# A change to a kernel

A Trainium2 kernel in Tile. Each change is traced through the code before it is run; then its result is given, and at the end why.

## The inputs

From the reference program:

~~~python
kernel_name = 'mk_flamingo_gated_d4_seqx_r8_c030b7'
~~~

The reference program's inputs, by name, type and shape:

~~~text
x: float32 [4, 256, 256]
ctx_512: float32 [4, 256, 64]
g_xattn: float32 [4]
g_ffn: float32 [4]
L0_xattn_W_k: float32 [64, 64]
L0_xattn_b_k: float32 [64]
L0_xattn_ln_gamma: float32 [256]
L0_xattn_ln_beta: float32 [256]
L0_ffn_gate_w: float32 [256, 8]
L0_ffn_gate_b: float32 [8]
L0_ffn_expert_w: float32 [8, 256, 256]
L0_ffn_expert_b: float32 [8, 256]
L1_xattn_Wq: float32 [256, 256]
L1_xattn_Wkv_expand: float32 [512, 64]
L1_xattn_Wout: float32 [256, 256]
L1_ffn_w_gate: float32 [1024, 256]
L1_ffn_w_up: float32 [1024, 256]
L1_ffn_w_down: float32 [256, 1024]
L2_xattn_Wq: float32 [64, 64]
L2_xattn_Wk: float32 [64, 64]
L2_xattn_gamma_raw: float32 []
L2_ffn_w12: float32 [8, 256, 256]
L2_ffn_w3: float32 [8, 256, 128]
L2_ffn_router_w: float32 [8, 256]
L2_ffn_expert_bias: float32 [8]
L2_ffn_sw1: float32 [1024, 256]
L2_ffn_sw2: float32 [1024, 256]
L2_ffn_sw3: float32 [256, 1024]
L3_ffn_W_router: float32 [8, 256]
L3_ffn_W_sgate: float32 [1, 256]
L3_ffn_Ws_gate_up: float32 [256, 1408]
L3_ffn_Ws_down: float32 [704, 256]
L3_ffn_We_gate_up: float32 [8, 256, 352]
L3_ffn_We_down: float32 [8, 176, 256]
~~~

## The kernel

This version passes the check below. Parts that the changes do not touch are left out, as marked.

~~~python
from contextlib import ExitStack, contextmanager
import numpy as np
import concourse.bass as bass
import concourse.tile as tile
from concourse import mybir
from concourse._compat import with_exitstack
from concourse.masks import make_identity
F32 = mybir.dt.float32
BF16 = mybir.dt.bfloat16
U32 = mybir.dt.uint32
AF = mybir.ActivationFunctionType
ALU = mybir.AluOpType
# ... lines 13 to 15 left out
P = 128
B, S, D, C = 4, 256, 256, 64
NT = B * S // P
HT = NT // 2
TH = HT * P
KC = D // P
E = 8
# ... lines 23 to 30 left out
ROUND = 12582912.0
# ... lines 32 to 39 left out
CHUNKS2S = [P] * (SH2 // P)
CHUNKS3S = [min(P, SH3 - c) for c in range(0, SH3, P)]
NB = (2 * B * S + E * (P - 1)) // P
@with_exitstack
def flamingo(ctx: ExitStack, tc: tile.TileContext, a: dict, out: bass.AP):
    nc = tc.nc
    const = ctx.enter_context(tc.tile_pool(name="const", bufs=1))
    wpool = ctx.enter_context(tc.tile_pool(name="wpool", bufs=10))
    xtp = ctx.enter_context(tc.tile_pool(name="xtp", bufs=2))
    xnp = ctx.enter_context(tc.tile_pool(name="xnp", bufs=10))
# ... lines 50 to 53 left out
    def psum(stage, singles, doubles):
        with ExitStack() as both:
            for n, bufs in ((1, singles), (2, doubles)):
                if bufs:
                    pools[n] = both.enter_context(
                        tc.tile_pool(name=f"ps{n}_{stage}", bufs=bufs, space=PSUM, reuse_waits="tile")
                    )
            yield
    def bank(dtype=F32):
        return pools[1].tile([P, 512 if dtype == F32 else 1024], dtype, tag="b1", name="b1")
# ... lines 64 to 67 left out
    def sm(shape, name, dtype=F32):
        return small.tile([P, *shape], dtype, tag=name, name=name)
# ... lines 70 to 85 left out
    kv1 = until_l1.enter_context(tc.tile_pool(name="kv1", bufs=1))
# ... lines 87 to 101 left out
    rows = const.tile([P, 2, D], F32, tag="rows", name="rows")
    nc.sync.dma_start(rows[:, 0, :], a["ln_gamma"].partition_broadcast(P))
    nc.sync.dma_start(rows[:, 1, :], a["ln_beta"].partition_broadcast(P))
    gates = const.tile([P, 2, 4], F32, tag="gates", name="gates")
    nc.sync.dma_start(gates[:, 0, :], a["g_xattn"].partition_broadcast(P))
    nc.sync.dma_start(gates[:, 1, :], a["g_ffn"].partition_broadcast(P))
    gam = const.tile([P, 1], F32, tag="gam", name="gam")
    nc.sync.dma_start(gam, a["gamma_raw"].partition_broadcast(P))
    nc.sync.dma_start(cw[:, CW_K1:], a["cw"][:, CW_K1:])
    router = const.tile([P, KC, 3 * E + 1], F32, tag="router", name="router")
    nc.sync.dma_start(router, a["router"])
    rbias = const.tile([P, 2, E], F32, tag="rbias", name="rbias")
    nc.sync.dma_start(rbias[:, 0, :], a["gate_b"].partition_broadcast(P))
    nc.sync.dma_start(rbias[:, 1, :], a["expert_bias"].partition_broadcast(P))
    ebias = const.tile([16, P], F32, tag="ebias", name="ebias")
    nc.sync.dma_start(ebias, a["expert_b"].rearrange("(p f) -> p f", p=16))
    raw = [[weights(a["l1_w0"][j], FF1) for j in range(2)]]
    ws0 = [weights(a["expert_w"][j], KC * 2 * D) for j in range(E // 2)]
    had = const.tile([P, P], F32, tag="had", name="had")
    nc.sync.dma_start(had, a["hadamard"])
    ident = const.tile([P, P], F32, tag="ident", name="ident")
    make_identity(nc, ident)
    ones = const.tile([P, P], F32, tag="ones", name="ones")
    nc.gpsimd.memset(ones, 1.0)
    iota = const.tile([P, E], F32, tag="iota", name="iota")
    nc.gpsimd.iota(iota, [[1, E]], base=0, channel_multiplier=0, allow_small_or_imprecise_dtypes=True)
    neghalf = const.tile([P, HT], F32, tag="neghalf", name="neghalf")
# ... lines 129 to 145 left out
    def normalized(h, mv, rstd, shift):
        tiles = []
        for i in range(HT):
            xn = xnp.tile([P, D], F32, tag="xn", name="xn")
            nc.scalar.activation(
                xn, x[h * HT + i], AF.Identity, bias=shift[:, i : i + 1], scale=rstd[:, i : i + 1]
            )
            tiles.append(xn)
        return tiles
    def layernorm(h):
# ... lines 156 to 164 left out
        tiles = []
        for i in range(HT):
            xn = xnp.tile([P, D], F32, tag="xn", name="xn")
            nc.vector.tensor_scalar(
                xn, x[h * HT + i], mv[:, i, 0:1], rstd[:, i : i + 1], ALU.subtract, ALU.mult
            )
            tiles.append(xn)
        return tiles
    def transposed(tiles):
        xt = xtp.tile([P, KC, TH], F32, tag="xnT", name="xnT")
        for kc in range(KC):
            pt = bank()
            for i, xn in enumerate(tiles):
                nc.tensor.transpose(pt[:, i * P : (i + 1) * P], xn[:, kc * P : (kc + 1) * P], ident)
            evac(xt[:, kc, :], pt)
        return xt
    def project(dst, lhs, rhs):
        for kc in range(KC):
            nc.tensor.matmul(dst, lhs(kc), rhs(kc), start=kc == 0, stop=kc == KC - 1)
    def route(xt, c0, n):
        pl = bank()[:, : HT * n].rearrange("p (t e) -> p t e", e=n)
        for i in range(HT):
            project(
                pl[:, i, :], lambda kc: xt[:, kc, i * P : (i + 1) * P], lambda kc: router[:, kc, c0 : c0 + n]
            )
        return pl
    def in_order(engine=mybir.EngineType.PE):
        return tc.manual_schedule(engines={engine})
    def top2(vals, hot):
        m8 = sm([HT, E], "top_m8")
        i8 = sm([HT, E], "top_i8", U32)
        for i in range(HT):
            nc.vector.max(out=m8[:, i, :], in_=vals[:, i, :])
            nc.vector.max_index(out=i8[:, i, :], in_max=m8[:, i, :], in_values=vals[:, i, :])
        at = sm([HT, 2], "top_at")
        nc.vector.tensor_copy(at, i8[:, :, 0:2])
        io = iota.unsqueeze(1).to_broadcast([P, HT, E])
# ... lines 202 to 208 stand in the diff
            nc.vector.tensor_add(mask[:, :NT, :], hot[:, 0], hot[:, 1])
            pr = bank()[:, : (NT + 1) * E].rearrange("p (t e) -> p t e", e=E)
            for t in (NT, *range(NT)):
                r = (t + 1) % (NT + 1)
                nc.tensor.matmul(
                    pr[:, r:, :], onesb, mask[:, t : t + 1, :].to_broadcast([P, NT + 1 - r, E]),
                    start=t == NT, stop=False, skip_group_check=True,
                )
            nc.tensor.matmul(pr, before, mask, start=False, stop=True, skip_group_check=True)
            nb = self.sm([E], "d_nb")
            nc.vector.tensor_scalar(nb, pr[:, NT, :], 1.0 / P, 0.5 - 0.5 / P, ALU.mult, ALU.add)
            nc.vector.tensor_scalar_add(nb, nb, ROUND)
            nc.vector.tensor_scalar(nb, nb, ROUND, None, ALU.subtract)
            before_e = self.sm([E, E], "d_before")
            nc.vector.tensor_mul(before_e, lower, nb.unsqueeze(1).to_broadcast([P, E, E]))
            first = self.sm([E], "d_first")
            nc.vector.tensor_reduce(first, before_e, AX.X, ALU.add)
            end = self.sm([E], "d_end")
            nc.vector.tensor_add(end, first, nb)
            nc.vector.tensor_scalar_mul(first, first, float(P))
            place = self.sm([NT, E], "d_place")
            nc.vector.tensor_tensor(place, pr[:, :NT, :], first.unsqueeze(1).to_broadcast([P, NT, E]), ALU.add)
            pick = self.sm([2, NT, E], "d_pick")
# ... lines 232 to 239 stand in the diff
                ALU.is_ge,
            )
            of = self.sm([NB], "d_expert")
# ... lines 243 to 249 stand in the diff
        def sm(self, shape, name, dtype=F32):
# ... lines 251 to 275 stand in the diff
                xbT = self.pool.tile([P, KC, P], F32, tag="d_xT", name="d_xT", bufs=3)
                evac(xbT.rearrange("p k t -> p (k t)"), pt)
                state[n] = w, xbT
            def up(n):
                w, xbT = state[n]
                pg = bank()[:, : 2 * ff]
                project(pg, lambda kc: xbT[:, kc, :], lambda kc: w[:, kc * 2 * ff : (kc + 1) * 2 * ff])
                hb = self.pool.tile([P, ff], F32, tag="d_h", name="d_h", bufs=3)
                nc.scalar.activation(hb, pg[:, :ff], AF.Silu)
                nc.vector.tensor_mul(hb, hb, pg[:, ff:])
                state[n] = w, hb
            def turn_round(n):
                w, hb = state[n]
                pt = bank()[:, : parts * P]
                for c in range(parts):
                    nc.tensor.transpose(pt[:hs, c * P : (c + 1) * P], hb[:, c * hs : (c + 1) * hs], ident)
                hbT = self.pool.tile([P, parts * P], F32, tag="d_hT", name="d_hT", bufs=3)
                evac(hbT[:hs], pt[:hs])
                state[n] = w, hbT
            def down(n):
                w, hbT = state.pop(n)
                po = bank()[:, :D]
                for c in range(parts):
                    c0 = KC * 2 * ff + c * D
                    nc.tensor.matmul(
                        po, hbT[:hs, c * P : (c + 1) * P], w[:hs, c0 : c0 + D], start=c == 0, stop=c == parts - 1
# ... lines 302 to 323 stand in the diff
            project(
                pg[side][:hs],
                lambda kc: w[:, (side * KC + kc) * hs : (side * KC + kc + 1) * hs],
# ... lines 327 to 333 stand in the diff
    class Sparse:
        def __init__(self, hid, name, sizes, router, scale, ff, parts):
            self.hid, self.name, self.router, self.scale = hid, name, router, scale
            self.ff, self.parts = ff, parts
# ... lines 338 to 347 stand in the diff
            half = slice(h * HT, (h + 1) * HT)
            self.router(h, xt, self.hot[:, :, half], self.combine[:, half])
        def shared(self, h, xt):
            ws = self.ws
            hT = self.hid.tile([P, SH2 // P, TH], F32, tag="hT", name="hT")
            for j, (w, hs) in enumerate(ws):
                swiglu(hT[:hs, j, :], w, hs, xt)
                yield
            for i in range(HT):
                po = bank()[:, :D]
                for j, (w, hs) in enumerate(ws):
                    nc.tensor.matmul(
                        po, hT[:hs, j, i * P : (i + 1) * P], w[:hs, 4 * hs : 4 * hs + D],
                        start=j == 0, stop=j == len(ws) - 1,
                    )
                add_scaled(h * HT + i, po, self.scale(h, i))
                yield
        def work(self, h, n):
# ... lines 366 to 373 stand in the diff
    graph = const.tile([P, NT, S], F32, tag="graph", name="graph")
    gsim = kv1.tile([P, NT, S], F32, tag="gsim", name="gsim")
    def graph_projections(qkT2):
        for side, c0 in enumerate((CW_Q2, CW_K2)):
            pk = bank()
            for i in range(2):
                nc.tensor.matmul(
# ... lines 381 to 384 left out
    def graph_scores(h, qkT2):
        ps = [bank().rearrange("p (i s) -> p i s", i=2) for _ in range(2)]
# ... lines 387 to 395 left out
    def graph_rounds():
        for t in range(NT):
            left = gsim[:, t, :]
            for k in range(0, TOPK2, 8):
                m8 = sm([8], "g_m8")
                nc.vector.max(out=m8, in_=left)
                if k + 8 < TOPK2:
                    work = kv1.tile([P, S], F32, tag="g_work", name="g_work", bufs=3)
                    nc.vector.match_replace(out=work, in_to_replace=m8, in_values=left, imm_value=LOWEST)
                    left = work
                    yield
            last = (TOPK2 - 1) % 8
            nc.vector.scalar_tensor_tensor(
                graph[:, t, :], gsim[:, t, :], m8[:, last : last + 1], graph[:, t, :], ALU.is_ge, ALU.mult
            )
            yield
    rounds = graph_rounds()
    def graph_rows(n):
        for _ in range(n):
            next(rounds, None)
    def graph_batch(b):
        pt = bank()
# ... lines 418 to 428 left out
    def keys1(j):
        pk = [bank() for _ in range(2)]
# ... lines 431 to 436 left out
        for i in range(2):
            src = pk[i].rearrange("p (h s) -> p h s", h=2)
            if i:
                nc.vector.tensor_scalar(dst[:, :, i, :], src, bk[:, C : C + 1], None, ALU.add)
            else:
                nc.scalar.activation(dst[:, :, i, :], src, AF.Identity, bias=bk[:, C : C + 1])
    def values1(h, it):
        pk = [bank()[:, : H1 * D1] for _ in range(2)]
# ... lines 445 to 454 left out
    wsums = [sm([2], "w_sum") for _ in range(3)]
# ... lines 456 to 461 left out
    def ternary_mean(n):
        pw = bank()[:, :2]
        nc.tensor.matmul(pw, ones, wsums[n], start=True, stop=True)
        m, r = mw[:, n : n + 1], rmw[:, n : n + 1]
        nc.vector.tensor_reduce(m, pw, AX.X, ALU.add)
        nc.vector.tensor_scalar(m, m, 1.0 / (FF1 * D), 1e-5, ALU.mult, ALU.max)
        nc.vector.reciprocal(r, m)
# ... lines 469 to 477 left out
    def choose(pl):
        lg = sm([HT, E], "r_lg")
        nc.vector.tensor_add(lg, pl, rbias[:, 0:1, :].to_broadcast([P, HT, E]))
        hot = sm([2, HT, E], "top_hot")
# ... lines 482 to 490 left out
    with tc.tile_pool(name="l0a", bufs=1) as lp:
# ... lines 492 to 530 left out
        def similarities(h, oT):
            sims = [[bank().rearrange("p (i s) -> p i s", i=2) for _ in range(2)] for _ in range(2)]
# ... lines 533 to 548 left out
        def factors(square):
            ve = sm([HT], "s0_ve")
            nc.vector.tensor_scalar(ve, square, 1.0 / (S * 256.0), 1e-6, ALU.mult, ALU.add)
# ... lines 552 to 554 left out
        def softmax0(pss, rstd, between=lambda: None):
# ... lines 556 to 559 left out
            for i in range(HT):
                nc.vector.scalar_tensor_tensor(
                    sim[:, i, :], pss[i // 2][:, i % 2, :], rstd[:, i : i + 1], rows[:, 1, :], ALU.mult, ALU.add
                )
                if i % 2:
# ... lines 565 to 567 left out
                    for k in (i - 1, i):
                        nc.scalar.activation(
                            sim[:, k, :], sim[:, k, :], AF.Exp, bias=nmax[:, k : k + 1], accum_out=ssum[:, k : k + 1]
# ... lines 571 to 574 left out
        def add0(h, sim, ssum):
            rec = sm([HT], "s0_rec")
            nc.vector.reciprocal(rec, ssum)
            nc.vector.tensor_scalar_mul(rec, rec, gate(0, 0))
            for i in range(HT):
                add_scaled(h * HT + i, sim[:, i, :], rec[:, i : i + 1])
        stats1 = statistics(1)
        eb_parts = tc.dram_tile([3, E * D], BF16, name="eb_parts")
        for n in range(3):
            eb_n = const.tile([16, P], BF16, tag=f"eb_{n}", name=f"eb_{n}")
# ... lines 585 to 588 left out
        eb = const.tile([P, 2 * D], BF16, tag="eb", name="eb")
# ... lines 590 to 599 left out
        weighted = softmax0(pss, rstd, lambda: oT.append(out_of(1, xt)))
# ... lines 601 to 609 left out
        pl = route(xt0, 0, E)
        weighted = softmax0(pss, rstd)
        counts0 = choose(pl)
        add0(1, *weighted)
    l1a = until_l1.enter_context(tc.tile_pool(name="l1a", bufs=2))
    identb = const.tile([P, P], BF16, tag="identb", name="identb")
    nc.vector.tensor_copy(identb, ident)
    onesb = const.tile([P, P], BF16, tag="onesb", name="onesb")
    nc.gpsimd.memset(onesb, 1.0)
    cmask = const.tile([P, 3, P], BF16, tag="cmask", name="cmask")
    nc.gpsimd.memset(cmask, 0.0)
    for blk in (0, 2):
        nc.gpsimd.affine_select(
# ... lines 623 to 632 stand in the diff
    )
    lower = const.tile([P, E, E], F32, tag="lower", name="lower")
    nc.gpsimd.memset(lower, 1.0)
    nc.gpsimd.affine_select(
        out=lower, in_=lower, pattern=[[1, E], [-1, E]], compare_op=ALU.is_ge, fill=0.0, base=-1,
        channel_multiplier=0,
# ... lines 639 to 646 stand in the diff
        pes = [bank() for _ in range(E // 2)]
        for j, pe in enumerate(pes):
            nc.tensor.matmul(
                pe, onesb[32 * j : 32 * j + 3, :], eb[32 * j : 32 * j + 3, :], start=True, stop=False
            )
        means = []
        for j, pe in enumerate(pes):
            for kc in range(KC):
                nc.tensor.matmul(
                    pe, xt[:, kc, i * P : (i + 1) * P], ws0[j][:, kc * 2 * D : (kc + 1) * 2 * D],
                    start=False, stop=kc == KC - 1,
                )
            if j % 2 == 0:
                re = l0f.tile([P, 4, D], F32, tag="re", name="re", bufs=3)
                means.append(re)
            for e in (2 * j, 2 * j + 1):
                nc.scalar.activation(
                    re[:, e % 4, :], pe[:, (e % 2) * D : (e % 2 + 1) * D], AF.Relu, scale=counts[:, i, e : e + 1]
# ... lines 665 to 672 left out
    def add_mean(t):
        add_scaled(t, means.pop(t), gate(1, 0))
    stats1 = statistics(1)
    shared_copies[0] = False
    wq = weights(a["l1_wq"], KC * 4 * P)
    raw += [[weights(a[f"l1_w{n}"][j], FF1) for j in range(2)] for n in (1, 2)]
    means = {}
    def ffn_tile(t, rounds, early=lambda: None):
        parts = dense(t % HT, *((xt0, counts0) if t < HT else (xt1, counts1)))
# ... lines 682 to 687 left out
        means[t] = sum_up(parts)
# ... lines 689 to 695 left out
    nc.scalar.activation(
        graph.rearrange("p t s -> p (t s)"), gsim.rearrange("p t s -> p (t s)"), AF.Sigmoid, scale=1.0 / 16.0
    )
    nc.scalar.activation(gam, gam, AF.Sigmoid)
# ... lines 700 to 703 left out
    pl = route(xt1, 0, E)
    part_of_keys(1)
    chosen = []
    def choose_and_clip():
        chosen.append(choose(pl))
# ... lines 709 to 716 left out
    stats1 = []
    ffn_tile(4, 2)
    ternary_mean(1)
    ternary_scale(1)
    ffn_tile(5, 5, lambda: ternary_clip(1))
    tiles1 = normalized(0, *stats1)
    ternary_round(1)
# ... lines 724 to 732 stand in the diff
            return slice(32 * n, 32 * (n + 1))
        def masked():
            pn = [bank() for _ in range(4)]
            for n in range(4):
                nc.tensor.matmul(
                    pn[n][:, : 3 * P].rearrange("p (a k) -> p a k", a=3)[:, 0::2, :], identb,
                    cmask[:, 0::2, :], start=True, stop=False,
                )
            return pn
        class Maxima:
            def __init__(self, b, xt):
                self.b = b
                tok = slice((b % 2) * S, (b % 2 + 1) * S)
                self.qT = lp.tile([P, 4, S], F32, tag="qT1", name="qT1", bufs=3)
                for j in range(4):
                    pq = bank()[:, :S]
                    project(
                        pq, lambda kc: wq[:, kc * 512 + j * P : kc * 512 + (j + 1) * P],
                        lambda kc: xt[:, kc, tok],
                    )
                    evac(self.qT[:, j, :], pq)
            def score(self, j):
                b, qT = self.b, self.qT
                pn = masked()
                for n in range(4):
                    nc.tensor.matmul(
                        pn[n][:, :P], qT[group(n), j, :P], kT[group(n), j, b * S : b * S + P],
                        start=False, stop=True,
                    )
                for n in range(4):
                    nc.tensor.matmul(
                        pn[n][:, P : 3 * P], qT[group(n), j, P:], kT[group(n), j, b * S : (b + 1) * S],
# ... lines 765 to 773 left out
                if j % 2:
                    m3 = self.m3
                    self.max = lp.tile([P, 2, 4, 2], F32, tag="max1", name="max1")
                    to = [self.max[:, qt].rearrange("p n j -> p j n") for qt in range(2)]
                    nc.vector.tensor_copy(to[0], m3[:, :, :, 0])
                    nc.vector.tensor_tensor(to[1], m3[:, :, :, 1], m3[:, :, :, 2], ALU.min)
            def late(self, j):
                if j % 2 == 0:
                    return
                pt = bank()[:, :S]
# ... lines 784 to 791 left out
        class Sums:
            def __init__(self, b, qT):
                self.b, self.qT = b, qT
                self.att = [lp.tile([P, H1, D1], F32, tag=f"att1_{qt}", name=f"att1_{qt}") for qt in range(2)]
            def score(self, j):
                b, qT = self.b, self.qT
                pn = [bank() for _ in range(4)]
                for n in range(4):
                    nc.tensor.matmul(
                        pn[n][:, : 2 * P], kT[group(n), j, b * S : b * S + P], qT[group(n), j, :],
                        start=True, stop=True, skip_group_check=True,
                    )
                for n in range(4):
                    nc.tensor.matmul(
                        pn[n][:, 2 * P : 3 * P], kT[group(n), j, b * S + P : (b + 1) * S], qT[group(n), j, P:],
# ... lines 807 to 809 left out
                for n in range(4):
                    nc.scalar.activation(self.pT[:, n, :], pn[n][:, : 3 * P], AF.Exp, scale=0.25)
                for blk in (0, 2):
                    diagonal = self.pT[:, :, blk * P : (blk + 1) * P]
                    nc.gpsimd.affine_select(
                        out=diagonal, in_=diagonal, pattern=[[0, 4], [1, P]], compare_op=ALU.is_ge, fill=0.0,
                        base=0, channel_multiplier=-1,
                    )
                return self.pT
            def sum(self, j, pT):
                b = self.b
                if j % 2 == 0:
                    self.acc = bank().rearrange("p (j q) -> p j q", j=2)
                for n in range(4):
                    nc.tensor.matmul(
                        self.acc[group(n), j % 2, :], va[:, 2 * b, 4 * j + n, :], pT[:, n, : 2 * P],
# ... lines 826 to 871 left out
        with ExitStack():
# ... lines 873 to 882 left out
            for n in range(steps + 5):
# ... lines 884 to 908 left out
                if n == 3:
                    tiles = normalized(1, *stats1)
# ... lines 911 to 919 left out
    with tc.tile_pool(name="l1f", bufs=2) as lp:
# ... lines 921 to 926 left out
        class Tile:
            def __init__(self, t, xq, gs, cs):
                self.t, self.xq, self.gs, self.cs = t, xq, gs, cs
# ... lines 930 to 937 left out
            def up(self):
                z = lp.tile([P, FF1], F32, tag="z", name="z", bufs=3)
                for c in range(2):
                    pg = []
# ... lines 942 to 947 left out
                    sil = t512("gs1")
# ... lines 949 to 966 left out
            def transform(self):
# ... lines 968 to 978 left out
                hs = sm([1], "q_hs")
                nc.vector.reciprocal(hs, hm)
                nc.vector.tensor_scalar(hs, hs, self.cs, 128.0, ALU.mult, ALU.mult)
                work = lp.tile([P, FF1], F32, tag="hwork", name="hwork")
# ... lines 983 to 995 left out
            def down(self):
# ... lines 997 to 1003 left out
                add_scaled(self.t, po, self.coef)
        def quantized(h):
            tiles = normalized(h, *statistics(h))
            amax = sm([HT], "q_amax")
            for i in range(HT):
                nc.vector.tensor_reduce(
                    amax[:, i : i + 1], tiles[i], AX.X, ALU.max, apply_absolute_value=True
# ... lines 1011 to 1013 left out
            nc.vector.reciprocal(qs, amax)
            nc.vector.tensor_scalar_mul(qs, qs, 128.0)
            gs = sm([HT], "q_gs")
            nc.vector.tensor_scalar(gs, amax, mw[:, 0:1], 1.0 / 128.0, ALU.mult, ALU.mult)
            cs = sm([HT], "q_cs")
            nc.vector.tensor_scalar(cs, amax, mw[:, 1:2], 1.0 / 4096.0, ALU.mult, ALU.mult)
            out = []
            for i in range(HT):
                q = lp.tile([P, D], BF16, tag="xq", name="xq", bufs=6)
                nc.scalar.activation(tiles[i], tiles[i], AF.Copy, bias=ROUND, scale=qs[:, i : i + 1])
                nc.vector.tensor_scalar(q, tiles[i], ROUND, 127.0, ALU.subtract, ALU.min)
                out.append(Tile(h * HT + i, q, gs[:, i : i + 1], cs[:, i : i + 1]))
            return out
        cg = const.tile([P, 2], F32, tag="cg", name="cg")
        nc.vector.tensor_scalar(cg[:, 1:2], gam, gate(0, 2), 0.5, ALU.mult, ALU.mult)
        nc.vector.tensor_scalar(cg[:, 0:1], gam, -1.0, 1.0, ALU.mult, ALU.add)
        nc.vector.tensor_mul(cg[:, 0:1], cg[:, 0:1], gate(0, 2))
        def mix_graph(t0, n):
# ... lines 1032 to 1042 left out
            nc.gpsimd.tensor_mul(factor, factor, cg[:, 0:1].to_broadcast([P, n]))
            nc.gpsimd.tensor_mul(shift, shift, factor)
            nc.gpsimd.tensor_scalar_add(factor, factor, 1.0)
            for i in range(n):
                xt = x[t0 + i]
                nc.scalar.activation(
                    xt, xt, AF.Identity, bias=shift[:, i : i + 1], scale=factor[:, i : i + 1]
                )
                add_scaled(t0 + i, graph[:, t0 + i, :], cg[:, 1:2])
        with in_order():
            todo = quantized(0)
            for n in range(NT + 4):
# ... lines 1055 to 1061 left out
                ):
                    if 0 <= n - lag < NT:
# ... lines 1064 to 1074 left out
    hid = ctx.enter_context(tc.tile_pool(name="hid", bufs=1))
# ... lines 1076 to 1079 left out
    def empty_queries():
        for b in range(len(qTs), len(qTs) + 2):
            qT = l3q.tile([P, 2, G3, S], F32, tag=f"qT3_{b}", name=f"qT3_{b}")
            nc.gpsimd.memset(qT, 0.0)
            qTs.append(qT)
    def router2(h, xt, hot, combine):
        nc.scalar.activation(combine, route(xt, E, E), AF.Sigmoid)
        sel = sm([HT, E], "r_lg")
        nc.vector.tensor_add(sel, combine, rbias[:, 1:2, :].to_broadcast([P, HT, E]))
        top2(sel, hot)
    in_l2f = ctx.enter_context(ExitStack())
    l2f = in_l2f.enter_context(tc.tile_pool(name="l2f", bufs=2))
    ffn2 = Sparse(hid, "ffn2", CHUNKS2S, router2, lambda h, i: gate(1, 2), RT2, 1)
    ffn2.choose(0, ffn2.turn(0, first2))
    ffn2.work(0, 2)
# ... lines 1095 to 1101 stand in the diff
    nc.vector.tensor_scalar_add(den, den, 1e-9)
    nc.vector.reciprocal(den, den)
    nc.vector.tensor_scalar_mul(den, den, gate(1, 2))
# ... lines 1105 to 1111 stand in the diff
    def group(k):
        return slice(32 * k, 32 * (k + 1))
    class Maxima:
        def __init__(self, b, xt):
            self.b = b
            self.units = [(ah, qt, g0) for ah in range(2) for qt in range(2) for g0 in (0, 2)]
            self.qT = qTs[b]
            self.max = l3q.tile([P, 2, 2, 4, G3], F32, tag="max3", name="max3", bufs=2)
            tok = slice((b % 2) * S, (b % 2 + 1) * S)
            for g in range(G3):
                for k in range(4):
                    f = 32 * k + D3 * g
                    nc.sync.dma_start(self.qT[32 * k : 32 * k + D3, :, g, :], xt[f : f + D3, :, tok])
        def score(self, u, k, pn, half):
            ah, qt, g0 = self.units[u]
            nc.tensor.matmul(
                pn[:, half * S : (half + 1) * S], self.qT[group(k), ah, g0 + half, qt * P : (qt + 1) * P],
                kT[group(k), ah, self.b * S : (self.b + 1) * S], start=True, stop=True,
# ... lines 1130 to 1136 left out
        def late(self, u):
            ah, qt, g0 = self.units[u]
            if qt and g0:
                pt = bank()[:, :S]
# ... lines 1141 to 1148 left out
    class Sums:
        def __init__(self, b, qT):
            self.b, self.qT = b, qT
            self.units = [(ah, g0, kt) for ah in range(2) for g0 in (0, 2) for kt in range(2)]
            self.att = [l3a.tile([P, H3, D3], F32, tag=f"att3_{qt}", name=f"att3_{qt}") for qt in range(2)]
            self.pT = {}
        def score(self, u, k, pn):
            ah, g0, kt = self.units[u]
            c = self.b * S + kt * P
            nc.tensor.matmul(
                pn, kT[group(k), ah, c : c + P], self.qT[group(k), ah, g0 : g0 + 2, :], start=True, stop=True
            )
        def reduce(self, u, k, pn):
            if u not in self.pT:
                self.pT[u] = l3a.tile([P, 4, 2 * S], F32, tag="pT3", name="pT3", bufs=3)
            nc.scalar.activation(self.pT[u][:, k, :], pn, AF.Exp, scale=D3**-0.5)
        def sum(self, u):
            ah, g0, kt = self.units[u]
            if kt == 0:
                self.acc = bank()
            pT = self.pT.pop(u)
            for k in range(4):
                nc.tensor.matmul(
                    self.acc[group(k), :], va[:, 2 * self.b + kt, 4 * ah + k, :], pT[:, k, :],
# ... lines 1173 to 1177 left out
        def late(self, u):
# ... lines 1179 to 1181 left out
            pt = bank()
# ... lines 1183 to 1188 left out
            nc.vector.reciprocal(rec, ov[:, :, :, :, D3 : D3 + 1])
            nc.vector.tensor_scalar_mul(rec, rec, gate(0, 3))
            for qt in range(2):
                to = self.att[qt].rearrange("p (a k g) d -> p a k g d", a=2, k=4)[:, ah, :, g0 : g0 + 2, :]
                nc.vector.tensor_mul(to, ov[:, qt, :, :, :D3], rec[:, qt].to_broadcast([P, 4, 2, D3]))
# ... lines 1194 to 1197 left out
    def matmul_set(m, mk, s, sk, u):
        ms, ss = {k: bank() for k in mk}, {k: bank() for k in sk}
# ... lines 1200 to 1204 left out
            m.score(u, k, ms[k], 1)
        for k in mk:
            m.reduce(u, k, ms[k])
        for k in sk:
            s.reduce(u, k, ss[k])
    def router3(h, xt, hot, combine):
        pl = route(xt, 2 * E, E + 1)
        nmax = sm([HT], "r_max")
# ... lines 1213 to 1219 stand in the diff
        nc.vector.tensor_reduce(den, combine, AX.X, ALU.add)
        nc.vector.reciprocal(den, den)
        nc.vector.tensor_mul(combine, combine, den.unsqueeze(2).to_broadcast([P, HT, E]))
        top2(combine, hot)
    def scale3(h, i):
        return sgate[:, h * HT + i : h * HT + i + 1]
    STEPS = 8 * (B + 1)
    ws3 = []
    def attention():
        mx, sums, after, behind = Maxima(0, xt3[0]), None, [], []
        for n in range(STEPS + 1):
# ... lines 1231 to 1234 left out
            if not last:
                mixed = mx is not None and sums is not None
                matmul_set(
                    mx, () if mx is None else (0, 1) if mixed else range(4),
                    sums, () if sums is None else (2, 3) if mixed else range(4), u,
# ... lines 1240 to 1249 left out
            if mx is not None:
                behind.append(lambda m=mx, u=u: m.late(u))
            if sums is not None:
                after.append(lambda s=sums, u=u: s.sum(u))
                behind.append(lambda s=sums, u=u: s.late(u))
            if u == 3 and b + 1 < B:
                if b % 2:
                    xt3[0] = transposed(normalized((b + 1) // 2, *statistics((b + 1) // 2)))
                following = Maxima(b + 1, xt3[0])
            yield n
    xt3 = [None]
# ... lines 1261 to 1280 stand in the diff
    l3a = in_l3a.enter_context(tc.tile_pool(name="l3a", bufs=2))
    va = l3a.tile([P, NT, KV3, 32], F32, tag="va3", name="va3", bufs=1)
    nc.sync.dma_start(va, a["l3_v"])
    empty_queries()
    sgate = hid.tile([P, NT], F32, tag="sgate", name="sgate")
    ffn3 = None
    for n in attended:
# ... lines 1288 to 1293 stand in the diff
            ffn3.choose(0, xt3[0])
# ... lines 1295 to 1313 stand in the diff
            pass
    for t in range(NT):
        nc.sync.dma_start(out[t // 2, (t % 2) * P : (t % 2 + 1) * P, :], x[t])
def _kc(w):
    n = w.shape[1]
    return w.reshape(KC, P, n).transpose(1, 0, 2).reshape(P, KC * n)
def _chunks(up_gate, down, sizes):
# ... lines 1321 to 1323 left out
    for j, hs in enumerate(sizes):
        out[j, :, : 2 * hs] = _kc(gate[:, c : c + hs])
        out[j, :, 2 * hs : 4 * hs] = _kc(up[:, c : c + hs])
        out[j, :hs, 4 * hs : 4 * hs + D] = down[c : c + hs]
        c += hs
    return out
def _blocks(up, down):
    n = up.shape[2]
    out = np.zeros((E, P, KC * n + down.shape[1] * D), np.float32)
    out[:, :, : KC * n] = up.reshape(E, KC, P, n).transpose(0, 2, 1, 3).reshape(E, P, KC * n)
    out[:, : down.shape[2], KC * n :] = down.transpose(0, 2, 1, 3).reshape(E, down.shape[2], -1)
    return out.reshape(E * P, -1)
def _layout(i):
# ... lines 1337 to 1344 left out
    for h in range(H1):
        rows = slice(h * D1, (h + 1) * D1)
        k0 = 32 * h
        cw[:, CW_K1 + k0 : CW_K1 + k0 + D1] = wkv[rows].T
        wq1[:, k0 : k0 + D1] = wq[rows].T
# ... lines 1350 to 1356 left out
    while had.shape[0] < P:
        had = np.block([[had, had], [had, -had]])
# ... lines 1359 to 1367 left out
    ew = i["L0_ffn_expert_w"].reshape(E // 2, 2, KC, P, D).transpose(0, 3, 2, 1, 4)
    a = {
# ... lines 1370 to 1377 left out
        "router": router.reshape(KC, P, -1).transpose(1, 0, 2),
# ... lines 1379 to 1382 left out
        "expert_w": ew.reshape(E // 2, P, KC * 2 * D),
# ... lines 1384 to 1386 left out
        "l1_w0": i["L1_ffn_w_gate"].T.reshape(KC, P, FF1),
        "l1_w1": i["L1_ffn_w_up"].T.reshape(KC, P, FF1),
        "l1_w2": i["L1_ffn_w_down"].T.reshape(2, 4, P, D).transpose(0, 2, 1, 3).reshape(2, P, FF1),
        "l3_kT": kT.reshape(2, P, B * S).transpose(1, 0, 2),
        "l3_v": va.reshape(NT, P, KV3, 32).transpose(1, 0, 2, 3),
        "ffn2_s": _chunks((i["L2_ffn_sw1"].T, i["L2_ffn_sw2"].T), i["L2_ffn_sw3"].T, CHUNKS2S),
        "ffn2_r": _blocks(w12.transpose(0, 2, 1), w3.transpose(0, 2, 1).reshape(E, 1, RT2, D)),
        "ffn3_s": _chunks((sgu[:, :SH3], sgu[:, SH3:]), i["L3_ffn_Ws_down"], CHUNKS3S),
# ... lines 1395 to 1397 left out
def kernel(**inputs):
    import concourse.bacc as bacc
    from concourse.bass_utils import run_bass_kernel_spmd
# ... lines 1401 to 1411 left out
~~~

## The check

Each version is built for the chip and then run in the instruction-level simulator with its race detector on. The run must end, and the outputs must be finite and agree with the reference within bounds. A version can fail by a data race, a semaphore race, a deadlock, NaN or inf, wrong values, a read of memory that it has not written, or a refusal by the build. The simulator fills memory that was never written with NaN and refuses most reads of bytes that still belong to an earlier tile. Tile gives a tile its slot at its first write; tiles of one tag take their slots in the order in which the code first writes them, while other ready work may be reordered; a deadlock over slots is found when the kernel is built. The race detector takes semaphore waits and drains, with what follows from them, as order. Queue order serves between TensorE's matmuls and transposes, except in the row-tile case below; on another engine it does not order a compute instruction's write after an earlier compute instruction's read, whatever the distance. It also counts as data races, when nothing orders them, two engines on one PSUM bank and 32-partition quadrant, reads included; two matmuls from different row tiles of one tiling mode into one bank and quadrant; and two Pool instructions in which different Q7 cores both read or both write the same 16 partitions, the cores being counted from each operand's start partition. A wait on an engine's compute instruction covers its earlier compute instructions. Most reads of SBUF or PSUM bytes last written under another tensor's name are refused, padding included.

## Change 1, to the kernel above

~~~diff
--- before.py
+++ after.py
@@ -202,7 +202,7 @@
         for n in range(2):
             nc.vector.tensor_tensor(hot[:, n], io, at[:, :, n : n + 1].to_broadcast([P, HT, E]), ALU.is_equal)
     class Dispatch:
-        def __init__(self, name, pool, hot, combine):
+        def __init__(self, name, pool, hot, combine, ff, parts):
             self.name, self.pool = name, pool
             mask = self.sm([NT + 1, E], "d_mask", BF16)
             nc.gpsimd.memset(mask[:, NT, :], 0.0)
@@ -232,8 +232,13 @@
             nc.vector.tensor_mul(pick, hot, place.unsqueeze(1).to_broadcast([P, 2, NT, E]))
             at = self.sm([2, NT], "d_at")
             nc.vector.tensor_reduce(at, pick, AX.X, ALU.add)
-            self.at = self.sm([2, NT], "d_row", U32)
-            nc.vector.tensor_copy(self.at, at)
+            at = at.rearrange("p n t -> p (n t)")
+            blk = self.sm([2 * NT], "d_blk")
+            nc.vector.tensor_scalar(blk, at, 1.0 / P, 0.5 / P - 0.5, ALU.mult, ALU.add)
+            nc.vector.tensor_scalar_add(blk, blk, ROUND)
+            nc.vector.tensor_scalar(blk, blk, ROUND, None, ALU.subtract)
+            spot = self.sm([2 * NT], "d_spot")
+            nc.vector.scalar_tensor_tensor(spot, blk, -float(P), at, ALU.mult, ALU.add)
             ended = self.sm([NB, E], "d_ended")
             nc.vector.tensor_tensor(
                 ended, block.unsqueeze(2).to_broadcast([P, NB, E]), end.unsqueeze(1).to_broadcast([P, NB, E]),
@@ -243,7 +248,28 @@
             nc.vector.tensor_reduce(of, ended, AX.X, ALU.add)
             nc.vector.tensor_scalar(of, of, float(E - 1), float(P), ALU.min, ALU.mult)
             self.of = self.sm([NB], "d_of", U32)
-            nc.vector.tensor_scalar(self.of, of, part, None, ALU.add)
+            nc.vector.tensor_copy(self.of, of)
+            width = KC * 2 * ff + parts * D
+            self.spots = []
+            for h in range(2):
+                w = pool.tile([P, width], F32, tag="d_w", name="d_w", bufs=6)
+                hot_spot = w.bitcast(BF16)[:, : NT * P].rearrange("p (i c) -> p i c", c=P)
+                nc.vector.tensor_tensor(
+                    hot_spot, spot[:, h * NT : (h + 1) * NT].unsqueeze(2).to_broadcast([P, NT, P]),
+                    column.unsqueeze(1).to_broadcast([P, NT, P]), ALU.is_equal,
+                )
+                self.spots.append(hot_spot)
+            w = pool.tile([P, width], F32, tag="d_w", name="d_w", bufs=6).bitcast(BF16)
+            in_block = w[:, : 2 * NT * NB].rearrange("p (i c) -> p i c", c=NB)
+            nc.vector.tensor_tensor(
+                in_block, blk.unsqueeze(2).to_broadcast([P, 2 * NT, NB]),
+                block.unsqueeze(1).to_broadcast([P, 2 * NT, NB]), ALU.is_equal,
+            )
+            self.pairs = w[:, 2 * NT * NB : 8 * NT * NB].rearrange("p (i v c) -> p i v c", v=3, c=NB)
+            nc.vector.tensor_tensor(
+                self.pairs, in_block.unsqueeze(2).to_broadcast([P, 2 * NT, 3, NB]),
+                pair.unsqueeze(3).to_broadcast([P, 2 * NT, 3, NB]), ALU.mult,
+            )
             nc.vector.tensor_mul(pick, hot, combine.unsqueeze(1).to_broadcast([P, 2, NT, E]))
             self.coef = self.sm([2, NT], "d_coef")
             nc.vector.tensor_reduce(self.coef, pick, AX.X, ALU.add)
@@ -251,25 +277,38 @@
             return self.pool.tile([P, *shape], dtype, tag=name, name=name, bufs=1)
         def indices(self, ap):
             return bass.IndirectOffsetOnAxis(ap=ap, axis=0)
-        def send(self, tiles):
-            for t, xn in enumerate(tiles):
-                for n in range(2):
-                    sent = nc.gpsimd.indirect_dma_start(
-                        out=rows_in, out_offset=self.indices(self.at[:, n, t : t + 1]), in_=xn, in_offset=None
-                    )
-                    if t + n:
-                        tc.declare_no_dep(sent.ins, group=self.name, reason="all pairs have rows of their own")
-                    tc.add_to_no_dep_group(self.name, sent.ins)
+        def invert(self):
+            pr = bank()[:, : 3 * NB]
+            for i in range(2 * NT):
+                nc.tensor.matmul(
+                    pr, self.spots[i // NT][:, i % NT, :], self.pairs[:, i].rearrange("p v c -> p (v c)"),
+                    start=i == 0, stop=i == 2 * NT - 1,
+                )
+            pr = pr.rearrange("p (v c) -> p v c", v=3)
+            tok = self.sm([NB], "d_tok")
+            nc.vector.tensor_copy(tok, pr[:, 1])
+            nc.vector.scalar_tensor_tensor(tok, pr[:, 0], float(P), tok, ALU.mult, ALU.add)
+            self.token = self.sm([NB], "d_token", U32)
+            nc.vector.tensor_copy(self.token, tok)
+            none = self.sm([NB], "d_none")
+            nc.vector.scalar_tensor_tensor(none, pr[:, 2], 0.0, unread, ALU.is_equal, ALU.mult)
+            nc.vector.scalar_tensor_tensor(tok, pr[:, 2], float(NT * P), tok, ALU.mult, ALU.add)
+            self.to = self.sm([NB], "d_to", U32)
+            nc.vector.tensor_add(self.to, tok, none)
         def experts(self, src, ff, parts):
             hs = ff // parts
             state = {}
             def load(n):
                 w = self.pool.tile([P, KC * 2 * ff + parts * D], F32, tag="d_w", name="d_w", bufs=6)
+                first = nc.values_load(
+                    self.of[0:1, n : n + 1], engines=[mybir.EngineType.SP], min_val=0, max_val=(E - 1) * P,
+                    skip_runtime_bounds_check_because="the number of experts is clamped to E - 1 above",
+                )
+                nc.sync.dma_start(w, src[bass.ds(first, P), :])
+                xb = self.pool.tile([P, D], F32, tag="d_x", name="d_x", bufs=5)
                 nc.gpsimd.indirect_dma_start(
-                    out=w, out_offset=None, in_=src, in_offset=self.indices(self.of[:, n : n + 1])
-                )
-                xb = self.pool.tile([P, D], F32, tag="d_x", name="d_x", bufs=5)
-                nc.sync.dma_start(xb, rows_in[n * P : (n + 1) * P, :])
+                    out=xb, out_offset=None, in_=rows_in, in_offset=self.indices(self.token[:, n : n + 1])
+                )
                 pt = bank()[:, :D]
                 for kc in range(KC):
                     nc.tensor.transpose(pt[:, kc * P : (kc + 1) * P], xb[:, kc * P : (kc + 1) * P], ident)
@@ -302,22 +341,27 @@
                     )
                 y = self.pool.tile([P, D], F32, tag="d_y", name="d_y", bufs=4)
                 evac(y, po)
-                nc.sync.dma_start(rows_out[n * P : (n + 1) * P, :], y)
+                sent = nc.gpsimd.indirect_dma_start(
+                    out=rows_out, out_offset=self.indices(self.to[:, n : n + 1]), in_=y, in_offset=None
+                )
+                if n:
+                    tc.declare_no_dep(sent.ins, group=self.name, reason="all pairs have rows of their own")
+                tc.add_to_no_dep_group(self.name, sent.ins)
             for step in range(NB + 3):
                 for lag, piece in enumerate((load, up, turn_round, down)):
                     if 0 <= step - lag < NB:
                         piece(step - lag)
         def collect(self):
+            rows = rows_out[: 3 * NT * P].rearrange("(n t p) d -> n t p d", t=NT, p=P)
             for t in range(NT):
+                y = self.pool.tile([P, 2, D], F32, tag="d_yt", name="d_yt", bufs=4)
+                nc.sync.dma_start(y, rows[1:, t].rearrange("n p d -> p n d"))
                 for n in range(2):
-                    y = self.pool.tile([P, D], F32, tag="d_yt", name="d_yt", bufs=8)
-                    nc.gpsimd.indirect_dma_start(
-                        out=y, out_offset=None, in_=rows_out, in_offset=self.indices(self.at[:, n, t : t + 1])
-                    )
-                    add_scaled(t, y, self.coef[:, n, t : t + 1])
+                    add_scaled(t, y[:, n], self.coef[:, n, t : t + 1])
                 yield
     def add_scaled(t, val, scale):
         nc.vector.scalar_tensor_tensor(x[t], val, scale, x[t], ALU.mult, ALU.add)
+    by_exp = [False]
     def swiglu(dst, w, hs, xt):
         pg = [bank(), bank()]
         for side in range(2):
@@ -327,7 +371,13 @@
                 lambda kc: xt[:, kc, :],
             )
         sil = t512("sil")
-        nc.scalar.activation(sil[:hs, :], pg[0][:hs], AF.Silu)
+        if by_exp[0]:
+            nc.scalar.activation(sil[:hs, :], pg[0][:hs], AF.Exp, scale=-1.0)
+            nc.vector.tensor_scalar_add(sil[:hs, :], sil[:hs, :], 1.0)
+            nc.vector.reciprocal(sil[:hs, :], sil[:hs, :])
+            nc.vector.tensor_mul(sil[:hs, :], pg[0][:hs], sil[:hs, :])
+        else:
+            nc.scalar.activation(sil[:hs, :], pg[0][:hs], AF.Silu)
         nc.vector.tensor_mul(dst, pg[1][:hs], sil[:hs, :])
     def shared_weights(name, sizes):
         return [(weights(a[name + "_s"][j, :, : 4 * hs + D], 4 * hs + D), hs) for j, hs in enumerate(sizes)]
@@ -338,10 +388,12 @@
             self.ws = shared_weights(name, sizes)
             self.hot = hid.tile([P, 2, NT, E], F32, tag="hot", name="hot")
             self.combine = hid.tile([P, NT, E], F32, tag="combine", name="combine")
-            self.xns, self.pieces = [], []
+            self.pieces = []
         def turn(self, h, tiles):
             xt = transposed(tiles)
-            self.xns += tiles
+            for i, xn in enumerate(tiles):
+                t = h * HT + i
+                nc.sync.dma_start(rows_in[t * P : (t + 1) * P, :], xn)
             self.pieces.append(self.shared(h, xt))
             return xt
         def choose(self, h, xt):
@@ -366,8 +418,10 @@
             for _ in range(n):
                 next(self.pieces[h])
         def dispatch(self, pool):
-            self.disp = Dispatch(self.name, pool, self.hot, self.combine)
-            self.disp.send(self.xns)
+            self.disp = Dispatch(self.name, pool, self.hot, self.combine, self.ff, self.parts)
+        def left(self):
+            for h in range(2):
+                yield from self.pieces[h]
         def experts(self):
             self.disp.experts(a[self.name + "_r"], self.ff, self.parts)
     until_l1.enter_context(in_order())
@@ -623,10 +677,18 @@
             out=cmask[:, blk, :], in_=cmask[:, blk, :], pattern=[[-1, P]], compare_op=ALU.is_ge, fill=NEG,
             base=0, channel_multiplier=1,
         )
-    rows_in = tc.dram_tile([NB * P, D], F32, name="rows_in")
-    rows_out = tc.dram_tile([NB * P, D], F32, name="rows_out")
-    zero = const.tile([P, D], F32, tag="zero", name="zero")
-    nc.gpsimd.memset(zero, 0.0)
+    rows_in = tc.dram_tile([NT * P, D], F32, name="rows_in")
+    rows_out = tc.dram_tile([(3 * NT + NB) * P, D], F32, name="rows_out")
+    column = const.tile([P, P], F32, tag="column", name="column")
+    nc.gpsimd.iota(column, [[1, P]], base=0, channel_multiplier=0, allow_small_or_imprecise_dtypes=True)
+    pair = const.tile([P, 2 * NT, 3], BF16, tag="pair", name="pair")
+    for i, (pattern, base, step) in enumerate(
+        (([[0, 2], [1, NT]], 0, 0), ([[0, 2], [0, NT]], 0, 1), ([[1, 2], [0, NT]], 1, 0))
+    ):
+        nc.gpsimd.iota(
+            pair[:, :, i].rearrange("p (n t) -> p n t", n=2), pattern, base=base, channel_multiplier=step,
+            allow_small_or_imprecise_dtypes=True,
+        )
     before = const.tile([P, P], BF16, tag="before", name="before")
     nc.gpsimd.affine_select(
         out=before, in_=onesb, pattern=[[1, P]], compare_op=ALU.is_ge, fill=0.0, base=-1, channel_multiplier=-1
@@ -639,8 +701,8 @@
     )
     block = const.tile([P, NB], F32, tag="block", name="block")
     nc.gpsimd.iota(block, [[1, NB]], base=0, channel_multiplier=0, allow_small_or_imprecise_dtypes=True)
-    part = const.tile([P, 1], F32, tag="part", name="part")
-    nc.gpsimd.iota(part, [[1, 1]], base=0, channel_multiplier=1, allow_small_or_imprecise_dtypes=True)
+    unread = const.tile([P, NB], F32, tag="unread", name="unread")
+    nc.gpsimd.iota(unread, [[P, NB]], base=3 * NT * P, channel_multiplier=1, allow_small_or_imprecise_dtypes=True)
     in_l0f = until_l1.enter_context(ExitStack())
     l0f = in_l0f.enter_context(tc.tile_pool(name="l0f", bufs=2))
     def dense(i, xt, counts):
@@ -724,9 +786,6 @@
     with ExitStack():
         lp = l1a
         wo = weights(a["l1_wo"], KC * D)
-        nc.sync.dma_start(
-            rows_in.rearrange("(n p) d -> p n d", p=P), zero.unsqueeze(1).to_broadcast([P, NB, D])
-        )
         def row(n):
             return slice(32 * n + D1, 32 * n + D1 + 1)
         def group(n):
@@ -1095,7 +1154,9 @@
     ffn2.choose(1, ffn2.turn(1, normalized(1, *statistics(1))))
     ffn2.work(0, 1)
     ffn2.dispatch(l2f)
-    ffn2.work(0, len(CHUNKS2S) + HT - 3)
+    ffn2.work(0, 2)
+    ffn2.disp.invert()
+    ffn2.work(0, 3)
     den = sm([NT], "r_den2")
     coef = ffn2.disp.coef
     nc.vector.tensor_add(den, coef[:, 0], coef[:, 1])
@@ -1105,7 +1166,6 @@
     nc.vector.tensor_mul(coef, coef, den.unsqueeze(1).to_broadcast([P, 2, NT]))
     nc.sync.dma_start(kT, a["l3_kT"])
     empty_queries()
-    ffn2.work(1, 1)
     ffn2.experts()
     def row(k):
         return slice(32 * k + D3, 32 * k + D3 + 1)
@@ -1213,7 +1273,9 @@
         nc.vector.tensor_reduce(nmax, pl[:, :, :E], AX.X, ALU.max, negate=True)
         nc.vector.tensor_tensor(combine, pl[:, :, :E], nmax.unsqueeze(2).to_broadcast([P, HT, E]), ALU.add)
         sg = sgate[:, h * HT : (h + 1) * HT]
-        nc.scalar.activation(sg, pl[:, :, E], AF.Sigmoid)
+        nc.scalar.activation(sg, pl[:, :, E], AF.Exp, scale=-1.0)
+        nc.vector.tensor_scalar_add(sg, sg, 1.0)
+        nc.vector.reciprocal(sg, sg)
         nc.vector.tensor_scalar_mul(sg, sg, gate(1, 3))
         nc.scalar.activation(combine, combine, AF.Exp)
         den = sm([HT], "r_den")
@@ -1261,20 +1323,17 @@
     attended = attention()
     with in_order(mybir.EngineType.DVE):
         back = ffn2.disp.collect()
-        for n, _ in enumerate(ffn2.pieces[1]):
-            if n < HT:
+        for n, _ in enumerate(ffn2.left()):
+            if 2 < n < 11:
                 next(back)
-            if n == HT - 1:
+            if n == 6:
                 ready = statistics(0)
-            if n == HT:
+            if n == 7:
                 tiles = normalized(0, *ready)
-            if n == HT + 1:
+            if n == 8:
                 xt3[0] = transposed(tiles)
-            if n > HT:
-                next(back, None)
-            if n > HT + 1:
-                for _ in range(2 if n % 2 else 1):
-                    next(attended)
+            if n > 8:
+                next(attended)
         for _ in back:
             pass
     in_l2f.close()
@@ -1288,6 +1347,7 @@
         if n == 8 * B - 5:
             ffn3 = Sparse(hid, "ffn3", CHUNKS3S, router3, scale3, RT3, 2)
             first3 = normalized(0, *statistics(0))
+            by_exp[0] = True
         if n == 8 * B:
             xt3[0] = ffn3.turn(0, first3)
         if n == 8 * B + 1:
@@ -1295,19 +1355,21 @@
         if n in (8 * B + 3, 8 * B + 5):
             ffn3.work(0, 1)
     in_l3a.close()
+    by_exp[0] = False
     l3f = ctx.enter_context(tc.tile_pool(name="l3f", bufs=2))
     ffn3.work(0, 2)
     ffn3.choose(1, ffn3.turn(1, normalized(1, *statistics(1))))
     ffn3.work(0, 1)
     ffn3.dispatch(l3f)
-    ffn3.work(0, len(CHUNKS3S) + HT - 5)
+    ffn3.work(0, 2)
+    ffn3.disp.invert()
     nc.vector.tensor_scalar_mul(ffn3.disp.coef, ffn3.disp.coef, gate(1, 3))
-    ffn3.work(1, 3)
+    ffn3.work(0, 2)
     ffn3.experts()
     with in_order(mybir.EngineType.DVE):
         back, done = ffn3.disp.collect(), 0
-        for n, _ in enumerate(ffn3.pieces[1]):
-            while done < min(NT, (7 * n + 5) // 5):
+        for n, _ in enumerate(ffn3.left()):
+            while done < min(NT, n - 2):
                 next(back)
                 done += 1
         for _ in back:
~~~

### Trace

1. The diff, hunk by hunk.
- `Dispatch.__init__` gains `ff, parts`.
- `self.at` goes. `blk`, `spot`, two `hot_spot` views and one `in_block`/`pairs` view come, the views in three tiles of tag `d_w`.
- `self.of` loses `part`.
- `send` becomes `invert`: one bank, 16 matmuls, `token` and `to`.
- `load` reads a register on SP, loads `w` by a plain DMA and gathers `xb` through `token`.
- `down` scatters `y` through `to`; `collect` uses plain loads of `[P, 2, D]`.
- `by_exp` switches Silu to Exp arithmetic.
- `turn` stores `xn` to `rows_in`; `left` chains the pieces.
- `rows_in` and `rows_out` change size; `column`, `pair`, `unread` replace `zero` and `part`; the zero fill goes.
- The ffn2 and ffn3 schedules and the router3 sigmoid change.

2. Constants. `NT` = 8, `HT` = 4, `NB` = (2048 + 1016)//128 = 23. `rows_out` has (24 + 23)·128 = 6016 rows. `unread` spans 3072 to 3072 + 22·128 + 127 = 6015, so the last row is in bounds.

3. Is `blk` the floor of the row over 128? With `at` = 128b + s, the value before rounding is b + s/128 + 1/256 − 1/2. At s = 0 it is b − 0.496; at s = 127 it is b + 0.496. Adding and then subtracting `ROUND` in separate instructions gives b at both ends. `spot` = at − 128·blk = s. All values are small integers, exact in fp32.

4. Does `invert` put the right pair in each row? Index i is n·8 + t, both in `at.rearrange("p n t -> p (n t)")` and in `pair`. The three iotas give `pair` v0 = t, v1 = partition, v2 = n + 1; the largest is 127, exact in bf16. `spots[i // NT][:, i % NT, :]` has a one at column s, and `pairs[:, i]` has (t, p, n+1) at block b. The matmul therefore sends them to partition s, columns b, 23+b and 46+b. Each (s, b) receives at most one pair, so the sum of 16 matmuls is exact. The first trip i = 0 has `start`, the last i = 15 has `stop`, and all cover the same 69 fp32 columns, 276 bytes of one bank. No other group shares that tile.

5. Indices. For a filled row `tok` = 128t + p, and `to` = tok + 1024 or tok + 2048, so 1024 to 3071. `none` is then zero. For an empty row pr is 0, `token` = 0, and `to` = `unread`, unique by partition and block. So every scatter index is unique, within one DMA and across all 23. That matters, since the Trainium skill's DMA page says a repeated index in one scatter keeps only one writer. `token` is copied before `tok` is overwritten, in traced order, and Tile orders that. Each DVE instruction here has one PSUM input.

6. Who writes what is read? `turn` stores rows t·128 onward for t = h·4 + i, so 1024 rows after both halves. Both turns of ffn2 and of ffn3 are traced before `experts`. Empty rows gather row 0, which is real data, so the missing zero fill costs nothing. `collect` reads `rows[1:, t]`, rows 1024 to 3071; each token has two experts, so all are written. n = 0 and 1 of `y` match n + 1 = 1 and 2, hence `coef[:, n]`.

7. Can the undeclared order of scatters race? `declare_no_dep` applies from n = 1 in the group of that name. The destination rows differ. The reads of ffn2 are outside ffn3's group, so ffn3's scatters still depend on them; the old `send` used the same pair of calls over `rows_in`.

8. Tag `d_w`, 6 slots. Dispatch takes slots 0 to 2, loads 0 to 2 take 3 to 5, and load 3 needs the slot of `spots[0]`. Its last reader is matmul i = 7 of `invert`, which both call sites trace before `experts()`. No cycle follows. Each load overwrites the full width, so no bf16 remains are read. Do the views fit? They need 1024 and 8·8·23 = 1472 bf16. ffn2's width is 4·RT2 + 256 fp32; RT2 is on a left-out line, and with parts = 1 it is at most 128, where 1536 bf16 hold 1472. A smaller RT2 would fail, but no printed line shows one.

9. `values_load` reads partition 0 of `of`, and `of` comes from the all-ones totals, equal on every partition. `ALU.min` with 7 and the factor 128 bound it at 896, and 896 + 128 = 1024 = E·P rows. Its SP reads depend on the `tensor_copy` into `self.of`. At most 23 values are loaded per layer; the register count is not printed.

10. New DVE operands: `pairs` is [P, 16, 3, 23], three free dims like `pick`. Output and inputs start at partition 0. The Pool iotas write SBUF only, from partition 0, so each Q7 core keeps its own partitions.

11. Generator counts for ffn2. `SH2` is left out, so the old loop is used: if len is 8, pieces have 12 yields, the old loop ran n = 0..10 and called `attended` 1+2+1+2+1 = 7 times. The new works of half 0 are 2+1+2+3 = 8, all swiglus. `left` then gives 4 + 12 = 16 trips, n = 0..15, and `attended` runs for n = 9..15, again 7 times. The counts agree.

12. First trips: n = 0..3 do the shared adds of tiles 0..3. `next(back)` at n = 3, 4, 5, 6 adds t = 0..3; at n = 6 it stands before `statistics(0)`. Then normalize at 7, transpose at 8, attention at 9. `next(back)` runs n = 3..10, exactly 8 yields, so it raises no StopIteration. `hT` has one buffer: half 1's first swiglu comes at n = 4, after half 0's last read. `xnT` has two: half 0's is free after its eighth swiglu, half 1's is read until n = 11, and the n = 8 transpose takes the free one.

13. ffn3: works of half 0 total 1+1+2+1+2+2 = 9. With six chunks there are 10 yields and `left` gives 11; `done < n - 2` reaches 8 at n = 10. Any remainder is drained by `for _ in back`. The chunk count is unseen, but the old `len(CHUNKS3S) + HT - 5` needs nothing more.

14. `by_exp`: g·1/(1+exp(−g)) is Silu; an overflow would need g below about −88, unlikely on a normalized input. The final `tensor_mul` takes one PSUM operand. The flag is read when `swiglu` runs, and both branches give the same function. The sigmoid of `sgate` follows the same form before the gate multiply.

15. Space: `zero` frees 1024 bytes per partition while `column`, `pair` and `unread` take about 700; the new `d_` tiles are small, and `d_yt` keeps 8 KiB.

16. Weighing. No printed line leads to a fault. The riskiest new access is the unordered scatter to `rows_out`; it is closed by `self.to` with `unread`, which makes all rows distinct. Remaining doubt lies in RT2 and in the builder's handling of the SP registers. The forecast is a pass.

Verdict before the run: it passes the check (chance of passing: 79 in 100).

### Result

The version passed the check.

## Why change 1 passed

A near version failed with a data race:

~~~text
RaceCondition: Single-core race (core 0)
WRITE(rows_out_507) without proper synchronization with prior op WRITE(rows_out_507) that updates DMASW2_49 to 32, but this WRITE only waited on DMASW2_49 >= 16. Both are SDMA packets (numbered per (queue, engine) ring, over the whole run, in the order their producers registered them): prior is packets on SWDGE queue 0 (qPoolDynamic) engines 8,9,10,11,12,13,14,15 (#10 on engine 0); current is packets on SWDGE queue 0 (qPoolDynamic) engines 0,1,2,3,4,5,6,7,8,9,10,11,12,13,14,15 (#16 on engine 0): the two DMAs spray these bytes over their engines differently (or the simulator does not know which [cut]
[cut]
~~~

From that version to this one (the hunks that bear on the fault; one other is left out):

~~~diff
--- before.py
+++ after.py
@@ -291,6 +291,9 @@
             self.token = self.sm([NB], "d_token", U32)
             nc.vector.tensor_copy(self.token, tok)
+            none = self.sm([NB], "d_none")
+            nc.vector.scalar_tensor_tensor(none, pr[:, 2], 0.0, unread, ALU.is_equal, ALU.mult)
+            nc.vector.scalar_tensor_tensor(tok, pr[:, 2], float(NT * P), tok, ALU.mult, ALU.add)
             self.to = self.sm([NB], "d_to", U32)
-            nc.vector.scalar_tensor_tensor(self.to, pr[:, 2], float(NT * P), tok, ALU.mult, ALU.add)
+            nc.vector.tensor_add(self.to, tok, none)
         def experts(self, src, ff, parts):
             hs = ff // parts
@@ -350,5 +353,5 @@
                         piece(step - lag)
         def collect(self):
-            rows = rows_out.rearrange("(n t p) d -> n t p d", t=NT, p=P)
+            rows = rows_out[: 3 * NT * P].rearrange("(n t p) d -> n t p d", t=NT, p=P)
             for t in range(NT):
                 y = self.pool.tile([P, 2, D], F32, tag="d_yt", name="d_yt", bufs=4)
@@ -675,5 +679,5 @@
         )
     rows_in = tc.dram_tile([NT * P, D], F32, name="rows_in")
-    rows_out = tc.dram_tile([3 * NT * P, D], F32, name="rows_out")
+    rows_out = tc.dram_tile([(3 * NT + NB) * P, D], F32, name="rows_out")
     column = const.tile([P, P], F32, tag="column", name="column")
     nc.gpsimd.iota(column, [[1, P]], base=0, channel_multiplier=0, allow_small_or_imprecise_dtypes=True)
@@ -698,6 +702,6 @@
     block = const.tile([P, NB], F32, tag="block", name="block")
     nc.gpsimd.iota(block, [[1, NB]], base=0, channel_multiplier=0, allow_small_or_imprecise_dtypes=True)
-    part = const.tile([P, 1], F32, tag="part", name="part")
-    nc.gpsimd.iota(part, [[1, 1]], base=0, channel_multiplier=1, allow_small_or_imprecise_dtypes=True)
+    unread = const.tile([P, NB], F32, tag="unread", name="unread")
+    nc.gpsimd.iota(unread, [[P, NB]], base=3 * NT * P, channel_multiplier=1, allow_small_or_imprecise_dtypes=True)
     in_l0f = until_l1.enter_context(ExitStack())
     l0f = in_l0f.enter_context(tc.tile_pool(name="l0f", bufs=2))
~~~

The place that could most easily break is the 23 scatters to `rows_out`, which `declare_no_dep` leaves unordered with "all pairs have rows of their own". That reason must also hold for block rows without a pair: 23·128 − 2048 = 896 of them, spread over at least seven blocks. For such a row all three sums from `invert` are 0, so `tok` is 0.

In the near version `self.to` came straight from `pr[:, 2]·NT·P + tok`, so every empty row went to row 0. Scatters of different blocks then wrote the same bytes with no wait between them. The message reports two writes of `rows_out` on the Pool queue, the later waiting only for 16 where the earlier brings the semaphore to 32. The pair is likely two such scatters.

Here `none` adds `unread` = 3072 + 128·block + partition exactly where `pr[:, 2]` is 0. Filled rows lie in 1024 to 3071, empty ones in 3072 to 6015, all distinct, inside the enlarged 6016 rows; `collect` cuts off the tail.

The rule is from the Trainium skill's DMA page: two DMAs on one queue are not ordered, and a repeated scatter index lands one writer. `collect` reads `rows[1:, t]`, so row 0 was never read and this race would probably leave the near version's outputs on a chip unharmed (not run).

The trace in hindsight. The forecast was right. Step 5 decided it: `to` is 1024 to 3071 for filled rows and `unread` for empty ones, unique by partition and block; step 7 tied this to `declare_no_dep`.

Two statements are false. Step 5: "Each DVE instruction here has one PSUM input": the copy into `self.token` and the `tensor_add` into `self.to` have none, which is harmless. Step 8: "A smaller RT2 would fail": the tile holds 2·(4·RT2 + 256) bf16, and at RT2 = 120 that is 1472, exactly enough, so only values below 120 fail.

Step 8 (RT2), step 11 (eight chunks) and step 13 (six chunks) rested on left-out lines. Step 13's appeal to the old `len(CHUNKS3S) + HT - 5` is no support: the old works of half 0 total the chunk count plus 4 whatever that count is, while the new 9 need at least five chunks. The pass settles that the views fit, that the generators do not run dry and that the 23 register loads of each layer build.

To carry over. When scatters are declared independent because each item has its own row, check the index that padding entries compute: padding entries that different scatters write must not share a row either, even in a region that nothing reads.
